# A change to a kernel

A Trainium2 kernel in raw Bass. Each change is traced through the code before it is run; then its result is given, and at the end why.

## The kernel

This version passes the check below. Parts that the changes do not touch are left out, as marked.

~~~python
from contextlib import ExitStack
import numpy as np
import concourse.bass as bass
from concourse import mybir
ALU = mybir.AluOpType
ACT = mybir.ActivationFunctionType
AX = mybir.AxisListType
F32 = mybir.dt.float32
BF16 = mybir.dt.bfloat16
F16 = mybir.dt.float16
U8 = mybir.dt.uint8
U16 = mybir.dt.uint16
I32 = mybir.dt.int32
U32 = mybir.dt.uint32
P = 128
ROUND = 1.5 * 2.0 ** 23
OFFSET = 1024.0
class Stage:
    def __init__(self, sem, step=1):
        self.sem, self.step, self.count = sem, step, 0
    def mark(self, instruction):
        instruction.then_inc(self.sem, self.step)
        self.count += self.step
        return self.sem, self.count
class Engine:
    def __init__(self, eng):
        self.eng, self.seen = eng, {}
    def need(self, *steps):
        for step in steps:
            if step is None:
                continue
            sem, value = step
            if self.seen.get(id(sem), 0) < value:
                self.seen[id(sem)] = value
                self.eng.wait_ge(sem, value)
        return self.eng
def build(nc, io):
    T, D = io["x"].shape
    H, HD = 16, D // 16
    E, K = io["router_wT"].shape[1], 4
    I = io["experts"].shape[1] // (E + 1) // (3 * D // P)
    NT, C = T // P, D // P
    PAIRS = H // 2
    REGION = T + P
    NTILE = (T * K - E) // P + E
    BIG = float(2 ** 17)
    SENT = -3.0e38
    FE = 2 * C * I + D
    LN255 = float(np.log(np.float64(255.0)))
    with ExitStack() as ctx:
        scopes = [ctx]
        def sb(name, shape, dt=F32):
            return scopes[-1].enter_context(nc.sbuf_tensor(name, shape, dt))
        def open_scope():
            scopes.append(ExitStack())
        def close_scope():
            scopes.pop().close()
        def stage(name, step=1):
            return Stage(ctx.enter_context(nc.semaphore(name)), step)
        pe, dve, act, pool, sp = (Engine(e) for e in (nc.tensor, nc.vector, nc.scalar, nc.gpsimd, nc.sync))
        x_sb = sb("x_sb", [P, NT, D])
        xn = sb("xn", [P, NT, D])
# ... lines 63 to 67 left out
        bias_e = sb("bias_e", [P, E])
        x2T = sb("x2T", [P, C, T])
        before = sb("before", [P, P], BF16)
        ones_sq = sb("ones_sq", [P, P], BF16)
# ... lines 72 to 84 left out
        ones = sb("ones", [1, P])
        ident = sb("ident", [P, P])
        ident_b = sb("ident_b", [P, P], BF16)
        gates = sb("gates", [P, 2])
        banks = ctx.enter_context(nc.psum_tensor("banks", [P, 8, 512], F32))
# ... lines 90 to 100 left out
        xT = sb("xT", [P, C, T])
        cT = x2T
        vT = xn[:].rearrange("p n d -> p (n d)").rearrange("p (c t) -> p c t", c=C)
        ld_x = stage("ld_x", 16)
# ... lines 105 to 107 left out
        got_x = ld_x.mark(nc.sync.dma_start(x_sb[:], io["x"].rearrange("(n p) d -> p n d", p=P)))
        for src, dst in ((io["wq"], wq), (io["wkv"], wkv)):
            got_w = ld_w.mark(nc.sync.dma_start(dst[:], src.rearrange("(c p) d -> p c d", p=P)))
        got_w = ld_w.mark(nc.sync.dma_start(rows[:], io["rows"]))
        got_w = ld_w.mark(nc.sync.dma_start(bv[:], io["bv"]))
# ... lines 113 to 116 left out
        consts = stage("consts")
        made = consts.mark(nc.gpsimd.memset(ident[:], 0.0))
        pool.need(made)
        made = consts.mark(nc.gpsimd.affine_select(out=ident[:], in_=ident[:], compare_op=ALU.not_equal, fill=1.0,
                                                   base=0, pattern=[[-1, P]], channel_multiplier=1))
        pool.need(made)
        consts.mark(nc.gpsimd.tensor_copy(ident_b[:], ident[:]))
        got_const = consts.mark(nc.gpsimd.memset(ones[:], 1.0))
        consts.mark(nc.gpsimd.memset(ones_sq[:], 1.0))
# ... lines 126 to 135 left out
        consts.mark(nc.gpsimd.affine_select(out=before[:], in_=ones_sq[:], compare_op=ALU.is_gt, fill=0.0,
                                            base=0, pattern=[[1, P]], channel_multiplier=-1))
# ... lines 138 to 145 left out
        def then(instruction):
            dve.need(chain.mark(instruction))
        root_s = stage("root_s")
        def first_inverse_root(out, var, tmp, y, n):
            then(nc.vector.tensor_scalar(tmp, var, 1e-5, None, ALU.add))
            act.need((chain.sem, chain.count))
            got = root_s.mark(nc.scalar.activation(y, tmp, ACT.Sqrt))
            dve.need(got)
            then(nc.vector.reciprocal(out, y))
            then(nc.vector.tensor_tensor(out, out, tmp, ALU.mult))
            then(nc.vector.tensor_tensor(out, out, y, ALU.add))
            then(nc.vector.tensor_scalar(out, out, 0.5, None, ALU.mult))
            then(nc.vector.reciprocal(out, out))
# ... lines 159 to 164 left out
        def layer_norm():
# ... lines 166 to 173 left out
            for n in range(NT):
                steps.append(normed.mark(nc.vector.tensor_scalar(xn[:, n, :], x_sb[:, n, :], mv[:, n, 0:1],
                                                                 rstd[:, n:n + 1], ALU.subtract, ALU.mult)))
            return steps
        turned = stage("turned")
        turned_out = stage("turned_out")
        free = {}
        def bank(k):
            return banks[:, k, :]
        def turn(src, dst, ready):
            out = []
            for g in range(NT // 2):
                k = g % 2
                pe.need(got_const, ready[2 * g], ready[2 * g + 1], free.get(k))
                for c in range(C):
                    for n in range(2):
                        ins = nc.tensor.transpose(bank(k)[:, (2 * c + n) * P:(2 * c + n + 1) * P],
                                                  src[:, 2 * g + n, c * P:(c + 1) * P], ident[:])
                got = turned.mark(ins)
                act.need(got)
                step = turned_out.mark(nc.scalar.copy(dst[:, :, 2 * g * P:(2 * g + 2) * P],
                                                      bank(k).rearrange("p (c t) -> p c t", c=C)))
                free[k] = step
                out.append(step)
            return out
        s_gate = stage("s_gate")
        pe.need(got_const, got_w, got_l)
        nc.tensor.matmul(bank(6)[:, 0:2], ones[:], rows[:, 3 * D:3 * D + 2], start=True, stop=True)
        ins = nc.tensor.matmul(bank(6)[:, 2:2 + E], ones[:], eb[:], start=True, stop=True)
        act.need(s_gate.mark(ins))
        s_gate.mark(nc.scalar.copy(bias_e[:], bank(6)[:, 2:2 + E]))
        gate_step = s_gate.mark(nc.scalar.activation(gates[:], bank(6)[:, 0:2], ACT.Tanh))
        free[6] = gate_step
        dve.need(got_x)
# ... lines 208 to 220 left out
        buf4_free = [None, None]
        def heads(row, w, w0, src, src_steps, scale, dst, keep_scale, split, count):
            for g in range(NT // 2):
                k = 2 + g % 2
                b = g % 2
                pe.need(src_steps[g], got_w, got_const, free.get(k))
                for n in range(2):
                    o = bank(k)[:, n * D:(n + 1) * D]
                    for c in range(C):
                        nc.tensor.matmul(o, src[:, c, (2 * g + n) * P:(2 * g + n + 1) * P], w[:, c, w0:w0 + D],
                                         start=(c == 0), stop=False)
                    ins = nc.tensor.matmul(o, ones[:], rows[:, row * D:(row + 1) * D], start=False, stop=True)
                dve.need(proj.mark(ins))
                ps = bank(k).rearrange("p (n h d) -> p n h d", n=2, h=H)
                then(nc.vector.tensor_reduce(amax[:], ps, AX.X, ALU.max, apply_absolute_value=True))
                s = keep_scale[:, 2 * g:2 * g + 2, :] if keep_scale is not None else sk[:]
                then(nc.vector.tensor_scalar(s, amax[:], scale / 127.0, 1e-8, ALU.mult, ALU.max))
                then(nc.vector.reciprocal(rec[:], s))
                if scale != 1.0:
                    then(nc.vector.tensor_scalar(rec[:], rec[:], scale, None, ALU.mult))
                rb = rec[:].unsqueeze(3).broadcast_to([P, 2, H, HD])
                ins = nc.vector.tensor_tensor(quant[:], ps, rb, ALU.mult)
                then(ins)
                free[k] = (chain.sem, chain.count)
                then(nc.vector.tensor_scalar(quant[:], quant[:], 127.0, -127.0, ALU.min, ALU.max))
                dve.need(buf4_free[b])
                if not split:
                    for n in range(2):
                        ins = nc.vector.tensor_scalar(q4[:, b, n, :, 0:3, :],
                                                      quant[:, n].unsqueeze(2).broadcast_to([P, H, 3, HD]),
                                                      ROUND, ROUND, ALU.add, ALU.subtract)
                else:
                    then(nc.vector.tensor_scalar(quant[:], quant[:], ROUND, ROUND, ALU.add, ALU.subtract))
                    sb_ = sk[:].unsqueeze(3).broadcast_to([P, 2, H, HD])
# ... lines 255 to 261 left out
                for n in range(2):
                    k2 = 4 + n
                    pe.need(step, free.get(k2))
                    tb = bank(k2).bitcast(BF16)
                    for pair in range(PAIRS):
                        ins = nc.tensor.transpose(tb[:, pair * P:(pair + 1) * P],
                                                  q4[:, b, n, 2 * pair:2 * pair + 2, :, :].rearrange("p h s d -> p (h s d)"),
                                                  ident_b[:])
                    act.need(turn4.mark(ins))
                    t0 = (2 * g + n) * P
                    tb = tb.rearrange("p (c t) -> p c t", c=PAIRS)
                    if split:
                        free[k2] = out4.mark(nc.scalar.copy(dst[:, :, t0:t0 + P], tb))
                    else:
                        act.need(zeroed)
                        nc.scalar.copy(dst[0:64, 0:H:2, t0:t0 + P], tb[0:64])
                        free[k2] = out4.mark(nc.scalar.copy(dst[64:P, 1:H:2, t0:t0 + P], tb[64:P]))
                buf4_free[b] = (turn4.sem, turn4.count)
            return (out4.sem, out4.count)
        k_ready = heads(1, wkv, 0, cT, [got_c] * 8, 1.0, kT, None, True, 0)
        q_ready = heads(0, wq, 0, xT, xT_steps, 0.25, qT, sq, False, 1)
        then(nc.vector.tensor_scalar(neg_sq[:], sq[:], -1.0, None, ALU.mult))
        vproj = stage("vproj")
        vout = stage("vout")
        for c in range(C):
            for t in range(T // 512):
                k = t % 2
                pe.need(free.get(k))
                for d in range(C):
                    ins = nc.tensor.matmul(bank(k), wkv[:, d, D + c * P:D + (c + 1) * P],
                                           cT[:, d, t * 512:(t + 1) * 512], start=(d == 0), stop=(d == C - 1))
                act.need(vproj.mark(ins), (turned.sem, turned.count))
                free[k] = vout.mark(nc.scalar.activation(vT[:, c, t * 512:(t + 1) * 512], bank(k), ACT.Identity,
                                                         bias=bv[:, c:c + 1]))
# ... lines 296 to 299 left out
        vTi = xT[:].bitcast(BF16)[:, :, 0:T]
        then(nc.vector.tensor_reduce(vmax[:], vT, AX.X, ALU.max, apply_absolute_value=True))
        then(nc.vector.tensor_scalar(sv[:], vmax[:], 1.0 / 127.0, 1e-8, ALU.mult, ALU.max))
        then(nc.vector.reciprocal(rv[:], sv[:]))
        for c in range(C):
            ins = nc.vector.tensor_scalar(vT[:, c, :], vT[:, c, :], rv[:, c:c + 1], 127.0, ALU.mult, ALU.min)
        then(ins)
        then(nc.vector.tensor_scalar(vT, vT, -127.0, ROUND, ALU.max, ALU.add))
        ins = nc.vector.tensor_scalar(vTi, vT, ROUND, None, ALU.subtract)
        v_round = ready4.mark(ins)
# ... lines 310 to 314 left out
        for g in range(NT // 4):
            k = 2 + g % 2
            pe.need(v_round, free.get(k))
            tb = bank(k).bitcast(BF16)
            for n in range(4):
                for c in range(C):
                    ins = nc.tensor.transpose(tb[:, (2 * n + c) * P:(2 * n + c + 1) * P],
                                              vTi[:, c, (4 * g + n) * P:(4 * g + n + 1) * P], ident_b[:])
            act.need(turn4.mark(ins))
            free[k] = out4.mark(nc.scalar.copy(v_int[:, 4 * g:4 * g + 4, :], tb.rearrange("p (n d) -> p n d", n=4)))
        v_ready = (out4.sem, out4.count)
        ones_b = sb("ones_b", [P, 2], BF16)
# ... lines 327 to 331 left out
        for g in range(NT // 4):
            k = 2 + g % 2
            pe.need(free.get(k))
            for n in range(4):
                ins = nc.tensor.matmul(bank(k)[0:2, (n // 2) * D:(n // 2 + 1) * D], ones_b[:], v_int[:, 4 * g + n, :],
                                       start=(n % 2 == 0), stop=(n % 2 == 1))
            dve.need(turn4.mark(ins))
# ... lines 339 to 341 left out
            free[k] = (chain.sem, chain.count)
            then(nc.vector.tensor_scalar(vs_lo, vs_lo, ident[0:2, 1:2], None, ALU.mult))
            then(nc.vector.scalar_tensor_tensor(out=v_corr[0:2, 2 * g:2 * g + 2, :].rearrange("p n d -> p (n d)"),
                                                in0=vs_hi, scalar=ident[0:2, 0:1], in1=vs_lo,
                                                op0=ALU.mult, op1=ALU.add))
        v_ready2 = (chain.sem, chain.count)
        close_scope()
        NB = 4
        NW = 3
        words = sb("words", [P, NW, T], U16)
        pT = sb("pT", [P, NB, NT, P], F16)
        MR = 8
# ... lines 354 to 365 left out
        U = NT * H
# ... lines 367 to 369 left out
        def score(out, u, k0):
            t, h = divmod(u, H)
            return nc.tensor.matmul(out, qT[:, h, t * P:(t + 1) * P], kT[:, h // 2, k0:k0 + 512], start=True, stop=True)
        def do_scores_max(u, m):
            j = 4 * u + m
            pe.need(k_ready, q_ready, maxd.get(j - 2), free.get(j % 2))
            scored[j] = s_mm.mark(score(bank(j % 2), u, m * 512))
        def do_max(u, m):
            j = 4 * u + m
            dve.need(scored[j], biasd.get(u - MR))
            maxd[j] = s_max.mark(nc.vector.tensor_reduce(hmax[:, u % MR, m:m + 1], bank(j % 2), AX.X, ALU.max))
        def do_bias(u):
            t, h = divmod(u, H)
            r = u % MR
            two = slice(r, r + 2)
            dve.need(maxd[4 * u + 7], biasd.get(u - MR))
            pool.need(s_two.mark(nc.vector.tensor_reduce(umax[:, two], hmax[:, two, :], AX.X, ALU.max)))
            pool.need(expd.get(2 * (u + 1 - MR) + 1), q_ready)
            pool.need(s_neg.mark(nc.gpsimd.tensor_tensor(nb_t[:, two], umax[:, two], neg_sq[:, t, h:h + 2], ALU.mult)))
            biasd[u] = biasd[u + 1] = s_bias.mark(nc.gpsimd.tensor_scalar(nbias[:, two], nb_t[:, two], LN255, None, ALU.add))
        def do_scores_exp(u, half):
            j = 2 * u + half
            pe.need(expd.get(j - 2), free.get(3 + 2 * (j % 2)), free.get(4 + 2 * (j % 2)))
            for m in range(2):
                ins = score(bank(3 + 2 * (j % 2) + m), u, (2 * half + m) * 512)
            scored2[j] = s_sc.mark(ins)
        def do_exp(u, half):
            t, h = divmod(u, H)
            j = 2 * u + half
            b0 = 3 + 2 * (j % 2)
            act.need(scored2[j], biasd[u], filled, turnd.get(u - NW))
            expd[j] = s_exp.mark(nc.scalar.activation(
                bytes_of[:, u % NW, half * (T // 2):(half + 1) * (T // 2), 0:1],
                banks[:, b0:b0 + 2, :].rearrange("p m (n o) -> p (m n) o", o=1), ACT.Exp,
                bias=nbias[:, u % MR:u % MR + 1], scale=sq[:, t, h:h + 1], accum_out=psums[:, t, h, half:half + 1]))
        def do_turn(u):
            sp.need(expd[2 * u + 1], pvd.get(u - NB))
            turnd[u] = s_turn[u % NB].mark(nc.sync.dma_start_transpose(pT[:, u % NB, :, :], word_f16[:, u % NW, :]))
        def do_pv(u, half):
            t, h = divmod(u, H)
            cols = slice(h * HD, (h + 1) * HD)
            pe.need(turnd[u], v_ready, v_ready2, normd.get(t - 1))
            for kt in range(half * NT // 2, (half + 1) * NT // 2):
                ins = nc.tensor.matmul(bank(7)[:, cols], pT[:, u % NB, kt, :], v_int[:, kt, cols],
                                       start=(kt == 0), stop=(kt == NT - 1))
                if kt % 2 == 0:
                    nc.tensor.matmul(bank(7)[:, cols], minus_offset[:], v_corr[:, kt // 2, cols], start=False, stop=False)
            step = s_pv.mark(ins)
            if half == 1:
                pvd[u] = step
        by = {name: stage(f"by_{name}") for name in ("pe", "dve", "act", "pool")}
        queue = {"pe": pe, "dve": dve, "act": act, "pool": pool}
        def does(name, instruction):
            return by[name].mark(instruction)
        hT_t = sb("hT_t", [P, C, P])
        stat = sb("stat", [P, 6])
# ... lines 426 to 441 left out
        def do_norm_scale(t):
            n = norm[:, t, :]
            pool.need(expd[2 * (t * H + H - 1) + 1])
            dve.need(does("pool", nc.gpsimd.tensor_tensor(n, psums[:, t, :, 0], psums[:, t, :, 1], ALU.add)))
            pool.need(does("dve", nc.vector.reciprocal(n, n)))
            normd[t] = does("pool", nc.gpsimd.tensor_scalar(n, n, 1e-8, None, ALU.max))
        def do_norm(t):
            dve.need(normd[t], pvd[t * H + H - 1])
            normd[t] = does("dve", nc.vector.tensor_tensor(
                heads_out[:, t, :].rearrange("p (h d) -> p h d", h=H), bank(7)[:, 0:D].rearrange("p (h d) -> p h d", h=H),
                norm[:, t, :].unsqueeze(2).broadcast_to([P, H, HD]), ALU.mult))
        def later(steps):
            for _ in range(steps):
                yield
        def pool_ops(*instructions):
            for make in instructions:
                step = does("pool", make())
                pool.need(step)
            return step
        def inverse_root(x, y, t1, x_step):
            dve.need(x_step)
# ... lines 463 to 468 left out
            for _ in range(3):
# ... lines 470 to 474 left out
                yield
            return a
        bank2 = {"written": None, "read": free.get(2)}
        def write_bank2(*instructions, last=True):
            pe.need(bank2["read"])
            for make in instructions:
                ins = make()
            bank2["written"] = does("pe", ins)
            return bank2["written"]
        def read_bank2(name, make):
            queue[name].need(bank2["written"])
            bank2["read"] = does(name, make())
            return bank2["read"]
        def close_layer(t):
            xt = x_sb[:, t, :]
            ts = slice(t * P, (t + 1) * P)
            yield from later(2)
            pe.need(normd[t])
            write_bank2(*(lambda c=c: nc.tensor.transpose(half_a[:, c * P:(c + 1) * P], heads_out[:, t, c * P:(c + 1) * P],
                                                          ident[:]) for c in range(C)))
            yield
            a = read_bank2("act", lambda: nc.scalar.copy(hT_t[:].rearrange("p c t -> p (c t)"), half_a))
            yield from later(3)
            pe.need(a, wp_scaled)
            for c in range(C):
                write_bank2(lambda: nc.tensor.matmul(half_a, hT_t[:, c, :], wp[:, c, :], start=(c == 0), stop=False))
                projecting[0] = True
                yield
            write_bank2(lambda: nc.tensor.matmul(half_a, ones[:], rows[:, 2 * D:3 * D], start=False, stop=True))
            projecting[0] = False
            yield
# ... lines 506 to 526 left out
            pe.need(a)
            write_bank2(*(lambda c=c: nc.tensor.transpose(half_a[:, c * P:(c + 1) * P], xn[:, t, c * P:(c + 1) * P],
                                                          ident[:]) for c in range(C)))
            yield
            a = x2T_ready[t] = read_bank2("act", lambda: nc.scalar.copy(
                x2T[:, :, ts], half_a.rearrange("p (c t) -> p c t", c=C)))
            yield from later(3)
            pe.need(a)
            write_bank2(*(lambda c=c: nc.tensor.matmul(half_a[:, 0:E], x2T[:, c, ts], wr[:, c, :], start=(c == 0),
                                                       stop=(c == C - 1)) for c in range(C)))
            yield
# ... lines 538 to 540 left out
        def choose_experts(t):
            dve.need(logit_ready[t])
            a = does("dve", nc.vector.scalar_tensor_tensor(out=w1[:], in0=logit[:], scalar=-1.0, in1=logit[:],
                                                           op0=ALU.mult, op1=ALU.min))
            pool.need(logit_ready[t])
            positive = logit_read[0] = pool_ops(lambda: nc.gpsimd.tensor_scalar(relu[:], logit[:], 0.0, None, ALU.max))
            yield from later(2)
            act.need(a)
            a = does("act", nc.scalar.activation(w2[:], w1[:], ACT.Exp))
            yield from later(3)
            pool.need(a)
# ... lines 552 to 575 left out
            dve.need(a)
            a = does("dve", nc.vector.max(top[:], choose[:]))
            yield
            pool.need(a)
# ... lines 580 to 589 left out
            pe.need(a)
            ranked = write_bank2(lambda: nc.tensor.matmul(half_b[:, 0:E], before[:], mask_b[:], start=True, stop=False),
                                 lambda: nc.tensor.matmul(half_b[:, 0:E], ones_sq[:], load[:], start=False, stop=True))
            a = read_bank2("dve", lambda: nc.vector.scalar_tensor_tensor(
                out=keys[:, t, :], in0=half_b[:, 0:E], scalar=-1.0, in1=key0[:], op0=ALU.mult, op1=ALU.add))
# ... lines 595 to 599 left out
            dve.need(a)
            a = does("dve", nc.vector.max(top_keys[:, t, :], keys[:, t, :]))
            yield
            pool.need(a)
# ... lines 604 to 612 left out
        def by_now(name):
            return by[name].sem, by[name].count
        x2T_ready = {}
        to_close, to_route = [], []
        def advance():
            if to_close and next(to_close[0][1], "over") == "over":
                t, _ = to_close.pop(0)
                to_route.append(choose_experts(t))
            if to_route and next(to_route[0], "over") == "over":
                to_route.pop(0)
        LAG_X, LAG_V = 3, 6
        for i in range(U + LAG_V):
            a, v = i - LAG_X, i - LAG_V
            for half in range(2):
# ... lines 627 to 638 left out
                if v >= 0 and v % H == H - 1:
                    do_norm_scale(v // H) if half == 0 else do_norm(v // H)
                if half == 0:
                    advance()
# ... lines 643 to 652 left out
        open_scope()
        over = (by_now("pe"), by_now("dve"), by_now("act"), by_now("pool"), expd[2 * U - 1])
        for k in range(8):
            free[k] = None
        W = sb("W", [P, E + 1, FE])
# ... lines 658 to 682 left out
        dve.need(*over)
        act.need(*over)
        counted = does("pe", nc.tensor.matmul(bank(0)[:, 0:E], ones_sq[:], load[:], start=True, stop=True))
        dve.need(counted)
        then(nc.vector.memset(ones_f[:], 1.0))
# ... lines 688 to 698 left out
        then(nc.vector.tensor_scalar(s1[:, 0:1], end[:, E - 1:E], -1.0, None, ALU.add))
        then(nc.vector.tensor_scalar(tile_no[:], lane[:], s1[:, 0:1], None, ALU.min))
        then(nc.vector.tensor_scalar(le[:], end[:], tile_no[:], None, ALU.is_le))
        then(nc.vector.tensor_reduce(e_t[:], le[:], AX.X, ALU.add))
        then(nc.vector.tensor_tensor(tmp[:], le[:], end[:], ALU.mult))
        then(nc.vector.tensor_reduce(s1[:, 1:2], tmp[:], AX.X, ALU.max))
        then(nc.vector.tensor_scalar(first[:], tile_no[:], s1[:, 1:2], None, ALU.subtract))
        then(nc.vector.tensor_scalar(s1[:, 0:1], e_t[:], float(REGION // P), None, ALU.mult))
        then(nc.vector.tensor_scalar(first_i[:], first[:], s1[:, 0:1], None, ALU.add))
        first_ready = (chain.sem, chain.count)
        then(nc.vector.tensor_scalar(spread[:], ident[:], e_t[:], None, ALU.mult))
        ld_list = stage("ld_list", 16)
        pool.need((st_x.sem, st_x.count), first_ready)
        got_list = ld_list.mark(nc.gpsimd.indirect_dma_start(
            out=lists[:], out_offset=None, in_=io["slots"].rearrange("(r p) o -> r (p o)", p=P),
            in_offset=bass.IndirectOffsetOnAxis(ap=first_i[:, 0:1].bitcast(U32), axis=0)))
        pe.need((chain.sem, chain.count))
        a = does("pe", nc.tensor.matmul(bank(1)[:, 0:P], ones_f[:], spread[:], start=True, stop=True))
        dve.need(a)
        then(nc.vector.tensor_copy(expert_i[:], bank(1)[0:1, 0:P]))
        expert_ready = (chain.sem, chain.count)
        pe.need(got_list)
        a = does("pe", nc.tensor.transpose(bank(0)[:, 0:P], lists[:], ident[:]))
        dve.need(a)
        then(nc.vector.tensor_copy(rows_i[:], bank(0)[:, 0:P]))
        rows_ready = (chain.sem, chain.count)
        shift = sb("shift", [P, E])
        pick = sb("pick", [P, NT, K, E])
        moved = sb("moved", [P, NT, K, E])
        weight = sb("weight", [P, NT, E])
        total = sb("total", [P, NT])
        y_f = sb("y_f", [P, NT, K])
        y_i = sb("y_i", [P, NT * K], I32)
        over_k = [P, NT, K, E]
        top_k = top_keys[:, :, 0:K]
        then(nc.vector.tensor_tensor(shift[:], end[:], ntile[:], ALU.subtract))
        then(nc.vector.tensor_scalar(shift[:], shift[:], float(P), None, ALU.mult))
        then(nc.vector.tensor_tensor(shift[:], shift[:], region0[:], ALU.subtract))
        then(nc.vector.tensor_tensor(pick[:], keys[:].unsqueeze(2).broadcast_to(over_k),
                                     top_k.unsqueeze(3).broadcast_to(over_k), ALU.is_equal))
        then(nc.vector.tensor_tensor(moved[:].rearrange("p n k e -> p (n k) e"), pick[:].rearrange("p n k e -> p (n k) e"),
                                     shift[:].unsqueeze(1).broadcast_to([P, NT * K, E]), ALU.mult))
        then(nc.vector.tensor_reduce(y_f[:], moved[:], AX.X, ALU.add))
        then(nc.vector.tensor_tensor(y_f[:], y_f[:], top_k, ALU.subtract))
        then(nc.vector.tensor_scalar(y_i[:], y_f[:].rearrange("p n k -> p (n k)"), BIG, None, ALU.add))
        y_ready = (chain.sem, chain.count)
        def weigh():
            then(nc.vector.tensor_scalar(weight[:], keys[:], 0.0, None, ALU.is_gt))
            then(nc.vector.tensor_tensor(weight[:], weight[:], score_e[:], ALU.mult))
            then(nc.vector.tensor_reduce(total[:], weight[:], AX.X, ALU.add))
            then(nc.vector.tensor_scalar(total[:], total[:], 1e-20, None, ALU.add))
            then(nc.vector.reciprocal(total[:], total[:]))
            then(nc.vector.tensor_scalar(total[:], total[:], 0.5, gates[:, 1:2], ALU.mult, ALU.mult))
            then(nc.vector.tensor_tensor(weight[:], weight[:], total[:].unsqueeze(2).broadcast_to([P, NT, E]), ALU.mult))
            then(nc.vector.tensor_tensor(moved[:], pick[:], weight[:].unsqueeze(2).broadcast_to(over_k), ALU.mult))
            then(nc.vector.tensor_reduce(share[:], moved[:], AX.X, ALU.add))
        weigh()
        J = NT + NTILE
        NX = 3
        xg = sb("xg", [P, NX, D])
        xgT = sb("xgT", [P, 2, C, P])
        gu = sb("gu", [P, 2, 2 * I])
        th = sb("th", [P, 2, I])
        hid = sb("hid", [P, 2, I])
        hidT = sb("hidT", [I, 2, P])
        NY = 3
        y_sb = sb("y_sb", [P, NY, D])
        half_gate = sb("half_gate", [P, 1])
        then(nc.vector.tensor_scalar(half_gate[:], gates[:, 1:2], 0.5, None, ALU.mult))
        ld_xg = [stage(f"ld_xg{n}", 16) for n in range(NX)]
        st_y = [stage(f"st_y{n}", 16) for n in range(NY)]
        names = ("t_turn", "t_copy", "t_gu", "t_clip", "t_tanh", "t_gate", "t_hid", "t_hturn", "t_hcopy", "t_down", "t_out")
        st = {n: stage(n) for n in names}
        done = {n: {} for n in names}
        fetched, stored = {}, {}
        pool.need((st_xn.sem, st_xn.count), rows_ready)
        def mark(name, j, ins):
            done[name][j] = st[name].mark(ins)
        def fetch(j):
            if j >= NT:
                g = j - NT
                pool.need(done["t_turn"].get(j - NX))
                fetched[j] = ld_xg[g % NX].mark(nc.gpsimd.indirect_dma_start(
                    out=xg[:, g % NX, :], out_offset=None, in_=io["x_norm"],
                    in_offset=bass.IndirectOffsetOnAxis(ap=rows_i[:, g:g + 1].bitcast(U32), axis=0)))
        def turn_rows(j):
            if j >= NT:
                pe.need(fetched[j], done["t_copy"].get(j - 2))
                for c in range(C):
                    ins = nc.tensor.transpose(bank(j % 2)[:, c * P:(c + 1) * P], xg[:, (j - NT) % NX, c * P:(c + 1) * P], ident[:])
                mark("t_turn", j, ins)
                act.need(done["t_turn"][j], done["t_gu"].get(j - 2))
                mark("t_copy", j, nc.scalar.copy(xgT[:, j % 2].rearrange("p c t -> p (c t)"), bank(j % 2)[:, 0:D]))
        def weights(j):
            if j < NT:
                pe.need(got_shared)
                return E
            pe.need(got_exp, expert_ready)
            return nc.tensor.value_load(expert_i[0:1, j - NT:j - NT + 1], min_val=0, max_val=E - 1)
        def gate_up(j, e):
            pe.need(done["t_clip"].get(j - 2), done["t_copy"].get(j) if j >= NT else x2T_ready[j])
            src = x2T[:, :, j * P:(j + 1) * P] if j < NT else xgT[:, j % 2]
            for c in range(C):
                w = W[:, bass.ds(e, 1), c * 2 * I:(c + 1) * 2 * I].rearrange("p o f -> p (o f)")
                ins = nc.tensor.matmul(bank(2 + j % 2)[:, 0:2 * I], src[:, c, :], w, start=(c == 0), stop=(c == C - 1))
            mark("t_gu", j, ins)
        def hidden(j):
            q = j % 2
            dve.need(done["t_gu"][j], done["t_hid"].get(j - 2), done["t_tanh"].get(j - 2))
            mark("t_clip", j, nc.vector.tensor_scalar(gu[:, q, :], bank(2 + q)[:, 0:2 * I], 7.0, -7.0, ALU.min, ALU.max))
            act.need(done["t_clip"][j], done["t_gate"].get(j - 2))
            mark("t_tanh", j, nc.scalar.activation(th[:, q, :], gu[:, q, 0:I], ACT.Tanh, scale=0.5))
        def hidden2(j):
            q = j % 2
            dve.need(done["t_tanh"][j], done["t_hturn"].get(j - 2), done["t_clip"][j])
            mark("t_gate", j, nc.vector.scalar_tensor_tensor(out=hid[:, q, :], in0=th[:, q, :], scalar=1.0,
                                                             in1=gu[:, q, 0:I], op0=ALU.add, op1=ALU.mult))
            dve.need(done["t_gate"][j])
            mark("t_hid", j, nc.vector.tensor_tensor(hid[:, q, :], hid[:, q, :], gu[:, q, I:2 * I], ALU.mult))
        def turn_hidden(j):
            q = j % 2
            pe.need(done["t_hid"][j], done["t_hcopy"].get(j - 2))
            mark("t_hturn", j, nc.tensor.transpose(bank(4 + q)[:, 0:P], hid[:, q, :], ident[:]))
        def copy_hidden(j):
            q = j % 2
            dve.need(done["t_hturn"][j], done["t_down"].get(j - 2))
            mark("t_hcopy", j, nc.vector.tensor_copy(hidT[:, q, :], bank(4 + q)[:, 0:P]))
        def down(j, e):
            q = j % 2
            pe.need(done["t_hcopy"][j], done["t_out"].get(j - 2))
            w = W[:, bass.ds(e, 1), 2 * C * I:FE].rearrange("p o f -> p (o f)")
            mark("t_down", j, nc.tensor.matmul(bank(6 + q)[:, 0:D], hidT[:, q, :], w, start=True, stop=True))
        def finish(j):
            q = j % 2
            if j < NT:
                dve.need(done["t_down"][j])
                mark("t_out", j, nc.vector.scalar_tensor_tensor(out=x_sb[:, j, :], in0=bank(6 + q)[:, 0:D],
                                                                scalar=half_gate[:], in1=x_sb[:, j, :],
                                                                op0=ALU.mult, op1=ALU.add))
                return
            g = j - NT
            act.need(done["t_down"][j], stored.get(j - NY))
            mark("t_out", j, nc.scalar.copy(y_sb[:, g % NY, :], bank(6 + q)[:, 0:D]))
            sp.need(done["t_out"][j])
            stored[j] = st_y[g % NY].mark(nc.sync.dma_start(io["y_rows"][g * P:(g + 1) * P, :], y_sb[:, g % NY, :]))
        experts_of = {}
        for j in range(NT, NT + NX):
            fetch(j)
        for i in range(J + 4):
            if i < J:
                turn_rows(i)
                if i + NX < J and i >= NT:
                    fetch(i + NX)
            if 0 <= i - 4:
                down(i - 4, experts_of.pop(i - 4))
                finish(i - 4)
            if 0 <= i - 3 < J:
                turn_hidden(i - 3)
                copy_hidden(i - 3)
            if 0 <= i - 1 < J:
                experts_of[i - 1] = weights(i - 1)
                gate_up(i - 1, experts_of[i - 1])
                hidden(i - 1)
            if 0 <= i - 2 < J:
                hidden2(i - 2)
        NG = 8
        yg = sb("yg", [P, NG, D])
        ld_yg = [stage(f"ld_yg{n}", 16) for n in range(NG)]
        s_acc = stage("s_acc")
        st_o = stage("st_o", 16)
        acc = []
        pool.need(y_ready, *(stored[j] for j in range(J - NY, J)))
        for m in range(NT * K):
            t, k = divmod(m, K)
            pool.need(acc[m - NG] if m >= NG else None)
            got = ld_yg[m % NG].mark(nc.gpsimd.indirect_dma_start(
                out=yg[:, m % NG, :], out_offset=None, in_=io["y_rows"],
                in_offset=bass.IndirectOffsetOnAxis(ap=y_i[:, m:m + 1].bitcast(U32), axis=0)))
            dve.need(got, acc[-1] if acc else None)
            acc.append(s_acc.mark(nc.vector.scalar_tensor_tensor(out=x_sb[:, t, :], in0=yg[:, m % NG, :],
                                                                 scalar=share[:, t, k:k + 1], in1=x_sb[:, t, :],
                                                                 op0=ALU.mult, op1=ALU.add)))
            if k == K - 1:
                sp.need(acc[-1])
                st_o.mark(nc.sync.dma_start(io["out"].rearrange("(n p) d -> n p d", p=P)[t], x_sb[:, t, :]))
        sp.need((st_o.sem, st_o.count))
        close_scope()
def kernel(x, ctx_2048, g_xattn, g_ffn, L0_xattn_Wq, L0_xattn_bq, L0_xattn_Wkv, L0_xattn_bkv, L0_xattn_Wp,
           L0_xattn_bp, L0_ffn_router_w, L0_ffn_expert_bias, L0_ffn_gate_w, L0_ffn_up_w, L0_ffn_down_w,
           L0_ffn_shared_gate_w, L0_ffn_shared_up_w, L0_ffn_shared_down_w):
    import concourse.bacc as bacc
    from concourse.bass_utils import run_bass_kernel_spmd as run
    n = np.asarray
    D = x.shape[-1]
    bkv = n(L0_xattn_bkv)
    gate = np.concatenate([n(L0_ffn_gate_w), n(L0_ffn_shared_gate_w)[None]])
    up = np.concatenate([n(L0_ffn_up_w), n(L0_ffn_shared_up_w)[None]])
    down = np.concatenate([n(L0_ffn_down_w), n(L0_ffn_shared_down_w)[None]])
    parts = []
    for c in range(D // 128):
        parts += [gate[:, :, c * 128:(c + 1) * 128].transpose(2, 0, 1), up[:, :, c * 128:(c + 1) * 128].transpose(2, 0, 1)]
    experts = np.concatenate(parts + [down.transpose(2, 0, 1)], axis=2).reshape(128, -1)
    arrays = {
        "x": n(x).reshape(-1, D),
        "ctxT": n(ctx_2048).reshape(-1, D).T,
        "wq": n(L0_xattn_Wq), "wkv": n(L0_xattn_Wkv), "wp": n(L0_xattn_Wp),
        "rows": np.concatenate([n(L0_xattn_bq), bkv[:D], n(L0_xattn_bp), n(g_xattn).reshape(1),
                                n(g_ffn).reshape(1)])[None, :],
        "bv": bkv[D:].reshape(-1, 128).T,
        "router_wT": n(L0_ffn_router_w).T,
        "expert_bias": n(L0_ffn_expert_bias)[None, :],
        "experts": experts,
    }
    arrays = {k: np.ascontiguousarray(a) for k, a in arrays.items()}
    nc = bacc.Bacc("TRN2", target_bir_lowering=False, num_devices=1)
    io = {k: nc.dram_tensor(f"in_{k}", a.shape, mybir.dt.from_np(a.dtype), kind="ExternalInput").ap()
          for k, a in arrays.items()}
    T = arrays["x"].shape[0]
    io["out"] = nc.dram_tensor("out_y", (T, D), F32, kind="ExternalOutput").ap()
    E, K = arrays["router_wT"].shape[1], 4
    io["slots"] = nc.dram_tensor("slots", (E * (T + 128), 1), F32, kind="Internal").ap()
    io["x_norm"] = nc.dram_tensor("x_norm", (T, D), F32, kind="Internal").ap()
    io["y_rows"] = nc.dram_tensor("y_rows", (((T * K - E) // 128 + E) * 128, D), F32, kind="Internal").ap()
    build(nc, io)
    r = run(nc, [{f"in_{k}": a for k, a in arrays.items()}], core_ids=[0])
    return r.results[0]["out_y"].reshape(x.shape)
~~~

## The check

Each version is built for the chip and then run in the instruction-level simulator with its race detector on. The run must end, and the outputs must be finite and agree with the reference within bounds. A version can fail by a data race, a semaphore race, a deadlock, NaN or inf, wrong values, a read of memory that it has not written, or a refusal by the build. The simulator fills memory that was never written with NaN and refuses most reads of bytes that still belong to an earlier tile.

## Change 1, to the kernel above

~~~diff
--- before.py
+++ after.py
@@ -754,13 +754,14 @@
             then(nc.vector.tensor_reduce(share[:], moved[:], AX.X, ALU.add))
         weigh()
         J = NT + NTILE
-        NX = 3
+        NX = 4
         xg = sb("xg", [P, NX, D])
-        xgT = sb("xgT", [P, 2, C, P])
-        gu = sb("gu", [P, 2, 2 * I])
-        th = sb("th", [P, 2, I])
-        hid = sb("hid", [P, 2, I])
-        hidT = sb("hidT", [I, 2, P])
+        xgT = sb("xgT", [P, 3, C, P])
+        R = 4
+        gu = sb("gu", [P, R, 2 * I])
+        th = sb("th", [P, R, I])
+        hid = sb("hid", [P, R, I])
+        hidT = sb("hidT", [I, R, P])
         NY = 3
         y_sb = sb("y_sb", [P, NY, D])
         half_gate = sb("half_gate", [P, 1])
@@ -787,8 +788,10 @@
                 for c in range(C):
                     ins = nc.tensor.transpose(bank(j % 2)[:, c * P:(c + 1) * P], xg[:, (j - NT) % NX, c * P:(c + 1) * P], ident[:])
                 mark("t_turn", j, ins)
-                act.need(done["t_turn"][j], done["t_gu"].get(j - 2))
-                mark("t_copy", j, nc.scalar.copy(xgT[:, j % 2].rearrange("p c t -> p (c t)"), bank(j % 2)[:, 0:D]))
+        def copy_rows(j):
+            if j >= NT:
+                act.need(done["t_turn"][j], done["t_gu"].get(j - 3))
+                mark("t_copy", j, nc.scalar.copy(xgT[:, j % 3].rearrange("p c t -> p (c t)"), bank(j % 2)[:, 0:D]))
         def weights(j):
             if j < NT:
                 pe.need(got_shared)
@@ -797,37 +800,34 @@
             return nc.tensor.value_load(expert_i[0:1, j - NT:j - NT + 1], min_val=0, max_val=E - 1)
         def gate_up(j, e):
             pe.need(done["t_clip"].get(j - 2), done["t_copy"].get(j) if j >= NT else x2T_ready[j])
-            src = x2T[:, :, j * P:(j + 1) * P] if j < NT else xgT[:, j % 2]
+            src = x2T[:, :, j * P:(j + 1) * P] if j < NT else xgT[:, j % 3]
             for c in range(C):
                 w = W[:, bass.ds(e, 1), c * 2 * I:(c + 1) * 2 * I].rearrange("p o f -> p (o f)")
                 ins = nc.tensor.matmul(bank(2 + j % 2)[:, 0:2 * I], src[:, c, :], w, start=(c == 0), stop=(c == C - 1))
             mark("t_gu", j, ins)
+        def clip(j):
+            dve.need(done["t_gu"][j], done["t_hid"].get(j - R), done["t_tanh"].get(j - R))
+            mark("t_clip", j, nc.vector.tensor_scalar(gu[:, j % R, :], bank(2 + j % 2)[:, 0:2 * I], 7.0, -7.0, ALU.min, ALU.max))
+        def tanh(j):
+            act.need(done["t_clip"][j], done["t_gate"].get(j - R))
+            mark("t_tanh", j, nc.scalar.activation(th[:, j % R, :], gu[:, j % R, 0:I], ACT.Tanh, scale=0.5))
         def hidden(j):
-            q = j % 2
-            dve.need(done["t_gu"][j], done["t_hid"].get(j - 2), done["t_tanh"].get(j - 2))
-            mark("t_clip", j, nc.vector.tensor_scalar(gu[:, q, :], bank(2 + q)[:, 0:2 * I], 7.0, -7.0, ALU.min, ALU.max))
-            act.need(done["t_clip"][j], done["t_gate"].get(j - 2))
-            mark("t_tanh", j, nc.scalar.activation(th[:, q, :], gu[:, q, 0:I], ACT.Tanh, scale=0.5))
-        def hidden2(j):
-            q = j % 2
-            dve.need(done["t_tanh"][j], done["t_hturn"].get(j - 2), done["t_clip"][j])
+            q = j % R
+            dve.need(done["t_tanh"][j], done["t_hturn"].get(j - R))
             mark("t_gate", j, nc.vector.scalar_tensor_tensor(out=hid[:, q, :], in0=th[:, q, :], scalar=1.0,
                                                              in1=gu[:, q, 0:I], op0=ALU.add, op1=ALU.mult))
             dve.need(done["t_gate"][j])
             mark("t_hid", j, nc.vector.tensor_tensor(hid[:, q, :], hid[:, q, :], gu[:, q, I:2 * I], ALU.mult))
         def turn_hidden(j):
-            q = j % 2
             pe.need(done["t_hid"][j], done["t_hcopy"].get(j - 2))
-            mark("t_hturn", j, nc.tensor.transpose(bank(4 + q)[:, 0:P], hid[:, q, :], ident[:]))
+            mark("t_hturn", j, nc.tensor.transpose(bank(4 + j % 2)[:, 0:P], hid[:, j % R, :], ident[:]))
         def copy_hidden(j):
-            q = j % 2
-            dve.need(done["t_hturn"][j], done["t_down"].get(j - 2))
-            mark("t_hcopy", j, nc.vector.tensor_copy(hidT[:, q, :], bank(4 + q)[:, 0:P]))
+            dve.need(done["t_hturn"][j], done["t_down"].get(j - R))
+            mark("t_hcopy", j, nc.vector.tensor_copy(hidT[:, j % R, :], bank(4 + j % 2)[:, 0:P]))
         def down(j, e):
-            q = j % 2
             pe.need(done["t_hcopy"][j], done["t_out"].get(j - 2))
             w = W[:, bass.ds(e, 1), 2 * C * I:FE].rearrange("p o f -> p (o f)")
-            mark("t_down", j, nc.tensor.matmul(bank(6 + q)[:, 0:D], hidT[:, q, :], w, start=True, stop=True))
+            mark("t_down", j, nc.tensor.matmul(bank(6 + j % 2)[:, 0:D], hidT[:, j % R, :], w, start=True, stop=True))
         def finish(j):
             q = j % 2
             if j < NT:
@@ -844,25 +844,37 @@
         experts_of = {}
         for j in range(NT, NT + NX):
             fetch(j)
-        for i in range(J + 4):
-            if i < J:
-                turn_rows(i)
+        LAG_C, LAG_G, LAG_H, LAG_T, LAG_D = 1, 2, 3, 5, 6
+        for i in range(J + LAG_D):
+            def due(lag):
+                return i - lag if 0 <= i - lag < J else None
+            j = due(0)
+            if j is not None:
+                turn_rows(j)
+                copy_rows(j)
                 if i + NX < J and i >= NT:
                     fetch(i + NX)
-            if 0 <= i - 4:
-                down(i - 4, experts_of.pop(i - 4))
-                finish(i - 4)
-            if 0 <= i - 3 < J:
-                turn_hidden(i - 3)
-                copy_hidden(i - 3)
-            if 0 <= i - 1 < J:
-                experts_of[i - 1] = weights(i - 1)
-                gate_up(i - 1, experts_of[i - 1])
-                hidden(i - 1)
-            if 0 <= i - 2 < J:
-                hidden2(i - 2)
+            j = due(LAG_T)
+            if j is not None:
+                turn_hidden(j)
+                copy_hidden(j)
+            j = due(LAG_G)
+            if j is not None:
+                gate_up(j, experts_of[j])
+                clip(j)
+                tanh(j)
+            j = due(LAG_C)
+            if j is not None:
+                experts_of[j] = weights(j)
+            j = due(LAG_H)
+            if j is not None:
+                hidden(j)
+            j = due(LAG_D)
+            if j is not None:
+                down(j, experts_of.pop(j))
+                finish(j)
         NG = 8
-        yg = sb("yg", [P, NG, D])
+        yg = moved[:].rearrange("p n k e -> p (n k e)").rearrange("p (g d) -> p g d", g=NG)
         ld_yg = [stage(f"ld_yg{n}", 16) for n in range(NG)]
         s_acc = stage("s_acc")
         st_o = stage("st_o", 16)
~~~

### Trace

1. The hunks in order:
 - `NX` goes 3→4 (`xg`, `ld_xg`), `xgT` goes 2→3 slots, and `gu`, `th`, `hid`, `hidT` get `R = 4` slots.
 - `copy_rows` is split off; it waits `t_gu(j-3)` and writes `xgT[:, j % 3]`.
 - `gate_up` reads `xgT[:, j % 3]`; banks 2/3 stay.
 - `hidden` is split into `clip` and `tanh`; the old `hidden2` becomes `hidden` and loses its `t_clip[j]` wait.
 - `turn_hidden`, `copy_hidden` and `down` use `j % R` for SBUF and `j % 2` for banks 4/5 and 6/7.
 - The loop is rescheduled with lags 0, 1, 2, 3, 5, 6.
 - `yg` becomes a view of `moved`.

2. Sizes. `bank(k)` holds two D-wide halves in 512 words, so D=256 and C=2. Scores use m=0..3 of 512 keys, so T=2048 and NT=16. `transpose(bank(4 + ...)[:, 0:P], hid...)` fills 128 partitions, so I=128. E is not printed. `W` costs (E+1)*768*4 bytes per partition, and `BIG` = 131072 must exceed the E*2176 slots, so E is below 61. The view needs 16*4*E = 8*256, hence E=32. That gives `W` 101376 bytes and NTILE = 63+32 = 95, within the 128 lanes of `lists`; J=111. E=32 is consistent with every printed shape, though no line states it.

3. Space with E=32. Growth is `xg` 1024, `xgT` 1024, `gu` 2048, `th` 1024, `hid` 1024, `hidT` 1024, together 7168 bytes. The removed `yg` was 8192. The scope's total falls by 1024.

4. Are all producers recorded before `get` or `[...]` looks them up? For row j the iterations are turn and copy j, weights j+1, gate/clip/tanh j+2, hidden j+3, turn_hidden/copy_hidden j+5, down/finish j+6.
 - `copy_rows(j)` wants `t_gu(j-3)`, recorded at j-1.
 - `clip(j)` at j+2 wants `t_hid(j-4)` (j-1) and `t_tanh(j-4)` (j-2).
 - `hidden(j)` at j+3 wants `t_hturn(j-4)`, recorded at j+1.
 - `copy_hidden(j)` at j+5 wants `t_down(j-4)`, recorded at j+2.
 - `down(j)` at j+6 wants `t_out(j-2)`, recorded at j+4.
 - `experts_of[j]` is set at j+1, read at j+2, popped at j+6.
 
 None of these lookups silently gives None once the ring has wrapped.

5. Ends of the loop. At i=0 only `turn_rows(0)` and `copy_rows(0)` run, both doing nothing. At i=2 `gate_up(0)` waits `x2T_ready[0]` and then `clip(0)` and `tanh(0)` run. At i=16 row 16 is turned from `xg` slot 0, then `fetch(20)` waits `t_turn(16)` and rewrites slot 0. `range(J + 6)` ends at i=116, where `down(110)` runs. Every row finishes.

6. Deadlock? Each wait names an increment already emitted earlier in the program text, across all queues. Such waits cannot close a cycle.

7. Buffer reuse, row 20 against row 16. `gu` slot 0 was read by `tanh(16)` and `t_hid(16)`; `clip(20)` waits for both. `th` slot 0 was read by `t_gate(16)`; `tanh(20)` waits for it. `hid` slot 0 was read by transpose 16; `hidden(20)` waits `t_hturn(16)`. `hidT` slot 0 was read by `down(16)`; `copy_hidden(20)` waits. `xgT` slot 19%3=1 was last used by row 16; `copy_rows(19)` waits `t_gu(16)`.

8. Is the removed `t_clip[j]` wait missed? `hidden(j)` reads `gu`, written by DVE in `clip(j)`. It waits `t_tanh[j]`, and `tanh(j)` started only after `act.need(done["t_clip"][j], ...)`. The clip had completed before tanh ran.

9. PSUM. Banks 0/1: `turn_rows(j)` waits `t_copy(j-2)`. Banks 2/3: `gate_up(j)` waits `t_clip(j-2)`, the only reader. Banks 4/5: `turn_hidden(j)` waits `t_hcopy(j-2)`. Banks 6/7: `down(j)` waits `t_out(j-2)`. Before row 16, bank 0 was read for `rows_i` and bank 1 for `expert_i`; the pool waits `rows_ready` before fetching, and PE waits `fetched`.

10. `t_out` is raised by two engines: DVE for j=0..15, ACT from j=16. Could ACT's increment for 16 satisfy `down(17)`'s wait for 16 while `finish(15)` is unfinished? Formerly `finish(15)` stood before `copy_hidden(16)` on DVE, which `down(16)` awaits. Now at i=21 `copy_hidden(16)` precedes `finish(15)`, so that route is gone.

11. Another route: ACT's queue at i=22 is `copy_rows(22)`, `tanh(20)`, `finish(16)`. `tanh(20)` waits `t_clip(20)`, and `clip(20)` is on DVE at i=22, behind `finish(15)` from i=21. The Trainium skill's PSUM page gives VectorE and ScalarE queues as strict FIFO. Thus `t_out` reaches 16 from DVE before ACT can add the seventeenth. The old version used the same kind of DVE order for this semaphore. It closes, by one iteration's margin.

12. `ld_xg` and `st_y`: fetch j+4 on one semaphore follows `t_turn(j)`, itself after PE's wait for that semaphore. `y_sb` stores remain gated by `stored.get(j - NY)`. No two DMAs in flight share a count.

13. `yg` over `moved`. Last users of `moved` are the multiply and `tensor_reduce(share...)` in `weigh()`, both through `then`, so DVE waits their completion. The gathers wait `y_ready`, which is older than `weigh()`, so it does not cover them. They also wait `stored[108..110]`. Each store follows `t_out` on ACT, `t_down` on PE and `t_hcopy` on DVE, and the last is behind `weigh()`'s waits. That orders the overwrite. `share` and `y_i` are separate tensors. Slot reuse waits `acc[m - NG]`, and each gather fills a whole [128, 256] slot before its read.

14. Accumulation reads `x_sb` written by `finish(j<16)` on DVE. `down(17)` waits for `t_out` 16, and the last stores follow it, so these writes have completed before a gather lands.

15. Registers: a value from `value_load` now lives from j+1 through j+6, six rows instead of four. The Trainium skill does not say how many registers PE has. Two more scalars are modest, but this stays a small unknown. Unprinted lines 658 to 682 hold the scope's allocations and W loads; `weights(j)` still waits `got_shared` or `got_exp` before `gate_up`.

16. Weighing: no fault is followed to failure. The riskiest access is the gather into `moved`, closed by `pool.need(y_ready, *(stored[j] for j in range(J - NY, J)))`; next is the `t_out` handover, closed by `act.need(done["t_clip"][j], ...)` in `tanh(20)`. Residual doubt lies in E and registers. The forecast is a pass.

Verdict before the run: it passes the check (chance of passing: 84 in 100).

### Result

The version passed the check.

## Why change 1 passed

A near version failed with a data race:

~~~text
RaceCondition: Single-core race (core 0)
WRITE(xgT) without proper synchronization with prior op READ(xgT) which is PE instruction #8886, but this WRITE is only synchronized with PE instructions through #8884.
Prior Instruction I-19871 :  PE Matmult out=[dt.float32@banks_set+1024:[[4096, 128], [1, 256]]] in=[dt.float32@W_set:R[PE_tmp_19869][[25344, 128], [1, 256]], dt.float32@xgT_set:[[512, 128], [1, 128]]] start_tensor_calc=True stop_tensor_calc=False tile_size=(128, 128) tile_position=(0, 0) 
Current Instruction I-19855 : ACT TensorCopy wait:S[t_turn]>=3 out=[dt.float32@xgT_set:[[512, 128], [1, 256]]] in=[dt.float32@banks_set:[[4096, 128], [1, 256]]]  update:S[t_copy]++1
~~~

From that version to this one:

~~~diff
--- before.py
+++ after.py
@@ -757,5 +757,5 @@
         NX = 4
         xg = sb("xg", [P, NX, D])
-        xgT = sb("xgT", [P, 2, C, P])
+        xgT = sb("xgT", [P, 3, C, P])
         R = 4
         gu = sb("gu", [P, R, 2 * I])
@@ -791,6 +791,6 @@
         def copy_rows(j):
             if j >= NT:
-                act.need(done["t_turn"][j], done["t_gu"].get(j - 2))
-                mark("t_copy", j, nc.scalar.copy(xgT[:, j % 2].rearrange("p c t -> p (c t)"), bank(j % 2)[:, 0:D]))
+                act.need(done["t_turn"][j], done["t_gu"].get(j - 3))
+                mark("t_copy", j, nc.scalar.copy(xgT[:, j % 3].rearrange("p c t -> p (c t)"), bank(j % 2)[:, 0:D]))
         def weights(j):
             if j < NT:
@@ -801,5 +801,5 @@
         def gate_up(j, e):
             pe.need(done["t_clip"].get(j - 2), done["t_copy"].get(j) if j >= NT else x2T_ready[j])
-            src = x2T[:, :, j * P:(j + 1) * P] if j < NT else xgT[:, j % 2]
+            src = x2T[:, :, j * P:(j + 1) * P] if j < NT else xgT[:, j % 3]
             for c in range(C):
                 w = W[:, bass.ds(e, 1), c * 2 * I:(c + 1) * 2 * I].rearrange("p o f -> p (o f)")
~~~

The easiest place to break was `xgT` reuse. In one iteration `copy_rows(j)` is emitted before `gate_up(j-2)`, because `LAG_G` is 2. The newest matmul already recorded is therefore `gate_up(j-3)`, emitted at iteration j-1. Three slots with `done["t_gu"].get(j - 3)` fit that exactly: `copy_rows(19)` rewrites slot 1 and waits for `gate_up(16)`, its last reader.

The near version kept two slots and `get(j - 2)`. At iteration 18 that lookup returned `None`, and `need` skips `None`. The message shows the copy with only `wait:S[t_turn]>=3`, row 18 being the third row turned. It writes `xgT` slot 0, which the matmul into bank 2 (offset 1024) reads: `gate_up(16)`. The ids agree, since copy I-19855 was emitted before matmul I-19871.

The kernel before the change also had two slots and `get(j - 2)`. There `gate_up(i - 1)` ran one iteration after `turn_rows`, so the entry existed.

The deciding rule comes from the code: `get` finds only steps already emitted. The message confirms what the missing wait costs.

The other rings, of depth `R`, look up entries recorded in earlier iterations. `yg` over `moved` is held by `pool.need(y_ready, *(stored[j] for j in range(J - NY, J)))`.

On a chip. No chip run of this version is shown, and a pass in the simulator leaves that open.

The trace in hindsight. The forecast was right. Step 4 decided it: "`copy_rows(j)` wants `t_gu(j-3)`, recorded at j-1"; step 7 tied this to slot 1. Step 15 is false at "Two more scalars": the old loop held three values in `experts_of` at once, the new one holds six, so three more. Step 2 inferred E=32 from the view; the message's `W` row step of 25344 = 33*768 confirms it. The pass settles the register doubt for this build. Step 15 also left the unprinted allocations and `W` loads open. The result shows that the build accepted the space. The `t_out` handover of steps 10 and 11 raised no report.

To carry over. When a software pipeline's lags change, check for every `done[...].get(j - n)` that the named step is emitted before the lookup; otherwise it yields `None` and the buffer's reuse wait silently vanishes.
